# Sliding-window grouped-query attention and channel-mix feed-forward with residual normalisation

A Trainium2 kernel in raw Bass for eight cores, and a series of changes to it. Each change is traced through the code, then its result is given.

Each core handles 2048 rows in bf16 and writes one unrolled program per engine over numbered slots `n`; only semaphore counts order the engines against each other. The tensor engine computes scores into `psc`, the attention output into `po`, and every projection, FFN product and transpose of its own as a unit in one of three rotating `pm` banks, and a unit waits until the unit three places earlier has been evacuated. Scalar does the exponentials, squares and its share of the evacuations, vector the maxima, the normalisation, the remaining evacuations and the token-shift mixing, and gpsimd most of the loads and the small layer-norm arithmetic. Sync issues the transposing DMAs, among them `y_transpose`, which fills the two halves of `yT` from the normalised attention rows. The buffers `bufx` and `bufq` first hold inputs and query weights and are later reused for `xr`, `xk`, `kact` and `th`.

## The inputs

The reference program's inputs, by name, type and shape, before any split over the cores:

~~~text
L0_attn_x: float32 [4, 4096, 1024]
L0_attn_Wq: float32 [1024, 1024]
L0_attn_bq: float32 [1024]
L0_attn_Wk: float32 [1024, 128]
L0_attn_bk: float32 [128]
L0_attn_Wv: float32 [1024, 128]
L0_attn_bv: float32 [128]
L0_attn_Wo: float32 [1024, 1024]
L0_attn_bo: float32 [1024]
L0_ffn_W_r: float32 [1024, 1024]
L0_ffn_W_k: float32 [1024, 1024]
L0_ffn_W_v: float32 [1024, 1024]
L0_ffn_mu_r: float32 [1024]
L0_ffn_mu_k: float32 [1024]
~~~

## The kernel

This version passes the check below.

~~~python
import numpy as np
import concourse.bass as bass
import concourse.mybir as mybir
from concourse.bass_utils import run_bass_kernel_spmd
from contextlib import ExitStack
F32 = mybir.dt.float32
BF16 = mybir.dt.bfloat16
AF = mybir.ActivationFunctionType
ALU = mybir.AluOpType
D = 1024
KC = 8
B_ = 4
S = 4096
T = 2048
NT = 17
NB = 33
NKEY = 19
XC = 192 + T + 128
NP = 4 * NB
NH = 8
F0 = 54
FP = 14
NSLOT = F0 + FP * NH + 6
BIG = 1.0e30
XW = (512, 512, 512, 512, 320)
QLO = (128, 0, 0, 0, 0)
QHI = (512, 512, 512, 512, 192)
GSLOT = (None, 4, 20, 32, 44)
BT = 18
def plan_units():
    units, slot_units = [], {n: [] for n in range(-1, NSLOT)}
    def put(n, u):
        slot_units[n].append(len(units))
        units.append(u)
    put(-1, ("K", 0, 0))
    for dc in range(3):
        put(-1, ("q", 0, dc))
    todo = {0: [("q", 0, 3), ("q", 0, 4)], 1: [("q", 0, 5), ("q", 0, 6)], 2: [("q", 0, 7), ("V", 0, 0)]}
    todo.update({3: [("W", 0, 0)], 4: [("W", 0, 1)]})
    for g in range(1, 5):
        free = [n for n in range(GSLOT[g], NSLOT) if n not in (15, 16, 18, 19)]
        us = [("K", g, 0), ("V", g, 0), ("W", g, 0), ("W", g, 1)] + [("q", g, dc) for dc in range(8)]
        for n, u in zip(free, us):
            todo.setdefault(n, []).append(u)
    ffn = [("k", j) for j in range(4)] + [(a, t, nh) for a in "rv" for t in range(2) for nh in range(2)]
    for n in range(NSLOT):
        for u in todo.get(n, ()):
            put(n, u)
        tau, i = divmod(n - 10, 8)
        if 1 <= tau < NT and i in (0, 1):
            put(n, ("o", tau, i))
        if n in (15, 16):
            put(n, ("o", 0, n - 15))
        b, i = divmod(n - 2, 4)
        if 0 <= b < BT and n > 2:
            if n == 3:
                put(n, ("T", 0, 0))
            put(n, ("Tt"[i % 2], b, i // 2))
        h, f = divmod(n - F0, FP)
        if 0 <= h < NH and f < 12:
            u = ffn[f]
            put(n, ("k", h, u[1]) if u[0] == "k" else (u[0], 2 * h + u[1], u[2]))
    return units, slot_units
UNITS, SLOT = plan_units()
INDEX = {u: k for k, u in enumerate(UNITS)}
def plan_rows():
    used, sq1, y, sq2, fin = set(), [], [], [], []
    def place(n):
        while n in used and n < NP:
            n += 1
        used.add(n)
        return n
    tau = r = 0
    while tau < NT or r < 2 * NH:
        first = 17 if tau == 0 else 8 * tau + 12
        second = F0 + FP * (r // 2) + 11 + 2 * (r % 2)
        if r == 2 * NH or (tau < NT and first <= second):
            sq1.append(place(first))
            y.append(place(sq1[-1] + 2))
            tau += 1
        else:
            sq2.append(place(second))
            fin.append(place(sq2[-1] + 2))
            r += 1
    return sq1, y, sq2, fin
SQ1, YOUT, SQ2, FIN = plan_rows()
def plan_y():
    slots = {}
    for tau in range(NT):
        h = max(tau - 1, 0) // 2
        free = F0 + FP * (h - 1) - 9 if h >= 1 else 0
        slots.setdefault(max(YOUT[tau] + 1, free), []).append(tau)
    return slots
YT = plan_y()
BY_ACT = "KVqkrT"
ACT_COUNT, DVE_COUNT = [], []
for _u in UNITS:
    ACT_COUNT.append((ACT_COUNT[-1] if ACT_COUNT else 0) + (_u[0] in BY_ACT))
    DVE_COUNT.append((DVE_COUNT[-1] if DVE_COUNT else 0) + (_u[0] not in BY_ACT))
def build_nc():
    nc = bass.Bass("TRN2", target_bir_lowering=False)
    st = ExitStack()
    def dram(name, shape, kind="ExternalInput"):
        return nc.dram_tensor(name, shape, F32, kind=kind)
    def sb(name, shape, dt=BF16):
        return st.enter_context(nc.sbuf_tensor(name, shape, dt))
    def sem(name):
        return st.enter_context(nc.semaphore(name))
    xt_in = [dram("xt%d" % g, [4, 128, 2, XW[g]]) for g in range(5)]
    xres = dram("xres", [NT * 128, D])
    wq_in = dram("wq", [4, 128, KC, 256])
    wk_in = dram("wk", [128, KC, 128])
    wv_in = dram("wv", [128, KC, 128])
    wo_in = dram("wo", [KC, 128, D])
    wr_in = dram("wr", [KC, 128, D])
    wkf_in = dram("wkf", [KC, 128, D])
    wvf_in = dram("wvf", [KC, 128, D])
    cols_in = dram("cols", [128, 32])
    bo_in = dram("bo", [128, D])
    mask_in = dram("mask", [128, 2, 64])
    ident_in = dram("ident", [128, 256])
    out = dram("out", [T, D], "ExternalOutput")
    bufx = sb("bufx", [128, 2, KC, 512])
    bufq = sb("bufq", [128, KC, D])
    w16k = sb("w16k", [128, KC, 128])
    w16v = sb("w16v", [128, KC, 128])
    w16o = sb("w16o", [128, KC, D])
    w16r = sb("w16r", [128, KC, D])
    w16kf = sb("w16kf", [128, KC, D])
    w16vf = sb("w16vf", [128, KC, D])
    qy = sb("qy", [128, NT, 8, 128])
    k16 = sb("k16", [128, XC])
    vt = sb("vt", [128, 64 + XC + 64])
    v16 = sb("v16", [128, 2, NKEY, 128])
    p16 = sb("p16", [128, 2, 2, 2, 2, 320])
    pt = sb("pt", [128, 2, 2, 2, 5, 128])
    ao = sb("ao", [128, 2, 8, 128])
    zx = sb("zx", [128, 2, D], F32)
    yT = sb("yT", [128, 2, KC, 272])
    zb = sb("zb", [128, 2, D], F32)
    junk = sb("junk", [128, D])
    mask = sb("mask_s", [128, 2, 64])
    ident = sb("ident_s", [128, 256])
    cols = sb("cols_s", [128, 32], F32)
    bkm = sb("bkm", [128, 4], F32)
    nmax = sb("nmax", [128, 4, 2], F32)
    sall = sb("sall", [128, 2, 8], F32)
    rall = sb("rall", [128, 2, 8], F32)
    st1 = sb("st1", [128, 2, 12], F32)
    st2 = sb("st2", [128, 2, 12], F32)
    mhalf = sb("mhalf", [128, 1], F32)
    psc = st.enter_context(nc.psum_tensor("psc", [128, 4, 512], F32))
    po = st.enter_context(nc.psum_tensor("po", [128, 512], F32))
    pm = st.enter_context(nc.psum_tensor("pm", [128, 3, 512], F32))
    pm16 = pm[:, :, :].bitcast(BF16)
    xt = bufx
    krelu = vt[:, 0:1024].rearrange("p (a b) -> p a b", b=512)
    wq = [bufq[:, 2 * j:2 * j + 2, :].rearrange("p a (b c) -> p (a b) c", c=256) for j in range(4)]
    rows64, eye = ident[:, 0:128], ident[:, 128:256]
    qb = qy[:, :, :, :].rearrange("p t a b -> p (t a b)").rearrange("p (s a b) -> p s a b", a=8, b=64)
    xr = [bufx[:, 1 - h, 0:4, :].rearrange("p a (b c) -> p (a b) c", c=256) for h in range(2)]
    xk = [bufx[:, 1 - h, 4:8, :].rearrange("p a (b c) -> p (a b) c", c=256) for h in range(2)]
    kact = [bufq[:, 2 * h:2 * h + 2, :].rearrange("p a (b c) -> p (a b) c", c=256) for h in range(2)]
    th = [bufq[:, 4 + 2 * h:6 + 2 * h, :].bitcast(F32).rearrange("p a b -> p (a b)") for h in range(2)]
    bq_s, bk_s, bv_s = cols[:, 0:8], cols[:, 8:9], cols[:, 9:10]
    m_lo, m_hi = cols[:, 10:11], cols[:, 11:12]
    mur_s, muk_s = cols[:, 12:20], cols[:, 20:28]
    d_cols, d_mask, d_ident = sem("d_cols"), sem("d_mask"), sem("d_ident")
    d_bo = [sem("d_bo%d" % j) for j in range(2)]
    d_wk, d_wv, d_wo = sem("d_wk"), sem("d_wv"), sem("d_wo")
    d_wr, d_wkf, d_wvf = sem("d_wr"), sem("d_wkf"), sem("d_wvf")
    d_wq = [sem("d_wq%d" % j) for j in range(4)]
    d_xt = [sem("d_xt%d" % g) for g in range(5)]
    d_xres = [sem("d_xres%d" % j) for j in range(2)]
    d_out = [sem("d_out%d" % j) for j in range(2)]
    d_pt = [[sem("d_pt%d%d" % (r, j)) for j in range(2)] for r in range(2)]
    d_yT = [sem("d_yT%d" % j) for j in range(2)]
    s_qk, s_mm, s_av, s_lo = sem("s_qk"), sem("s_mm"), sem("s_av"), sem("s_lo")
    s_cst, s_mx, s_rc, s_nm = sem("s_cst"), sem("s_mx"), sem("s_rc"), sem("s_nm")
    s_ed, s_z2, s_pc, s_d, s_xk = sem("s_ed"), sem("s_z2"), sem("s_pc"), sem("s_d"), sem("s_xk")
    s_ka, s_xr = sem("s_ka"), sem("s_xr")
    s_ex, s_ea, s_ao, s_sq1 = sem("s_ex"), sem("s_ea"), sem("s_ao"), sem("s_sq1")
    s_y, s_sq2, s_o = sem("s_y"), sem("s_sq2"), sem("s_o")
    s_p, s_ln1, s_ln2 = sem("s_p"), sem("s_ln1"), sem("s_ln2")
    def key_group(b):
        return min((64 * b + 319) // 512, 4)
    def value_group(b):
        return min((b // 2 + 2 + b % 2) // 4, 4)
    def tensor(e):
        def qk(n):
            b, j = divmod(n, 4)
            if j == 0:
                e.wait_ge(s_ea, ACT_COUNT[INDEX[("K", key_group(b), 0)]])
            if b % 8 == 6 or b == 0:
                e.wait_ge(s_ea, ACT_COUNT[INDEX[("q", (b + 2) // 8, 2 * j + 1)]])
            if n >= 2:
                e.wait_ge(s_ex, n - 1)
            for g in range(2):
                e.matmul(psc[:, 2 * (n % 2) + g, 0:320],
                         qb[64 * g:64 * g + 64, b + 1, 2 * j:2 * j + 2, :],
                         k16[64 * g:64 * g + 64, 64 * b:64 * b + 320],
                         start=True, stop=False)
            for g in range(2):
                edges = psc[:, 2 * (n % 2) + g, 0:320].rearrange("p (c w) -> p c w", w=64)[:, 0:5:4, :]
                mm = e.matmul(edges, rows64[64 * g:64 * g + 64, :], mask[64 * g:64 * g + 64, :, :],
                              start=False, stop=True)
            mm.then_inc(s_qk, 1)
        def unit(u):
            kind, a, b = UNITS[u]
            bank = u % 3
            if u >= 3:
                if UNITS[u - 3][0] in BY_ACT:
                    e.wait_ge(s_ea, ACT_COUNT[u - 3])
                else:
                    e.wait_ge(s_ed, DVE_COUNT[u - 3])
            if kind in "Tt":
                g = "Tt".index(kind)
                if kind == "T":
                    e.wait_ge(s_nm, 2 * a + b + 1)
                src = p16[:, a % 2, b, g, :, :].rearrange("p s w -> p (s w)")
                for c in range(5):
                    mm = e.transpose(pm16[:, bank, 128 * c:128 * c + 128], src[:, 128 * c:128 * c + 128], eye)
            elif kind == "W":
                e.wait_ge(s_ea, ACT_COUNT[INDEX[("V", a, 0)]])
                if a == 0:
                    e.wait_ge(s_cst, 1)
                for c in range(-(-XW[a] // 128)):
                    lo = 512 * a + 64 - 64 * b + 128 * c
                    mm = e.transpose(pm16[:, bank, 128 * c:128 * c + 128], vt[:, lo:lo + 128], eye)
            elif kind in "KV":
                w, w_sem = (w16k, d_wk) if kind == "K" else (w16v, d_wv)
                if kind == "K":
                    e.wait_ge(d_xt[a], 64)
                if a == 0:
                    e.wait_ge(w_sem, 16)
                for kc in range(KC):
                    mm = e.matmul(pm[:, bank, 0:XW[a]], w[:, kc, :], xt[:, a % 2, kc, 0:XW[a]],
                                  start=(kc == 0), stop=(kc == KC - 1))
            elif kind == "q":
                if a == 0 and b % 2 == 0:
                    e.wait_ge(d_wq[b // 2], 16)
                for kc in range(KC):
                    mm = e.matmul(pm[:, bank, 0:QHI[a] - QLO[a]],
                                  wq[b // 2][:, kc, 128 * (b % 2):128 * (b % 2) + 128],
                                  xt[:, a % 2, kc, QLO[a]:QHI[a]],
                                  start=(kc == 0), stop=(kc == KC - 1))
            elif kind == "o":
                if b == 0:
                    e.wait_ge(s_ao, 2 * a + 1)
                if a == 0 and b == 0:
                    e.wait_ge(s_cst, 1)
                if a == 0 and b == 0:
                    e.wait_ge(d_wo, 128)
                for kc in range(KC):
                    mm = e.matmul(pm[:, bank, :], ao[:, a % 2, kc, :], w16o[:, kc, 512 * b:512 * b + 512],
                                  start=(kc == 0), stop=(kc == KC - 1))
            elif kind == "k":
                if b == 0:
                    e.wait_ge(s_xk, 8 * a + 8)
                if a == 0 and b == 0:
                    e.wait_ge(d_wkf, 128)
                for j in range(2):
                    dc = 2 * b + j
                    for kc in range(KC):
                        mm = e.matmul(pm[:, bank, 256 * j:256 * j + 256],
                                      w16kf[:, kc, 128 * dc:128 * dc + 128],
                                      xk[a % 2][:, kc, :],
                                      start=(kc == 0), stop=(kc == KC - 1))
            elif kind == "r":
                if a % 2 == 0 and b == 0:
                    e.wait_ge(s_xr, 8 * (a // 2) + 8)
                if a == 0 and b == 0:
                    e.wait_ge(d_wr, 128)
                for kc in range(KC):
                    mm = e.matmul(pm[:, bank, :],
                                  xr[(a // 2) % 2][:, kc, 128 * (a % 2):128 * (a % 2) + 128],
                                  w16r[:, kc, 512 * b:512 * b + 512],
                                  start=(kc == 0), stop=(kc == KC - 1))
            else:
                if a % 2 == 0 and b == 0:
                    e.wait_ge(s_ka, 4 * (a // 2) + 4)
                if a == 0 and b == 0:
                    e.wait_ge(d_wvf, 128)
                for kc in range(KC):
                    mm = e.matmul(pm[:, bank, :],
                                  kact[(a // 2) % 2][:, kc, 128 * (a % 2):128 * (a % 2) + 128],
                                  w16vf[:, kc, 512 * b:512 * b + 512],
                                  start=(kc == 0), stop=(kc == KC - 1))
            mm.then_inc(s_mm, 1)
        def av(b):
            r, k = b % 2, b // 2
            if b < BT:
                e.wait_ge(s_ea, ACT_COUNT[INDEX[("T", b, 1)]])
                e.wait_ge(s_ed, DVE_COUNT[INDEX[("t", b, 1)]])
            else:
                e.wait_ge(d_pt[r][0], 16 * ((b - BT) // 2 + 1))
                e.wait_ge(d_pt[r][1], 16 * ((b - BT) // 2 + 1))
            e.wait_ge(s_ed, DVE_COUNT[INDEX[("W", value_group(b), 1)]])
            if b >= 1:
                e.wait_ge(s_ao, b)
            even = [(0, 64, 2, k + r + 2), (0, 128, 0, k + r), (0, 128, 1, k + r + 1)]
            odd = [(0, 128, 3, k + 1), (0, 128, 4, k + 2), (64, 128, 2, k)]
            for kind, parts in enumerate((even, odd)):
                for m, (lo, hi, c, vc) in enumerate(parts):
                    if lo == 64:
                        e.wait_ge(s_lo, b + 1)
                    for g in range(2):
                        mm = e.matmul(po[64 * g:64 * g + 64, :].rearrange("p (s k q) -> p k s q", k=2, q=128)[:, kind, :, :],
                                      v16[lo:hi, (b + kind) % 2, vc, 64 * g:64 * g + 64],
                                      pt[lo:hi, r, :, g, c, :],
                                      start=(m == 0), stop=(m == 2),
                                      tile_position=(lo, 64 * g), skip_group_check=True)
                    if hi == 64:
                        mm.then_inc(s_lo, 1)
            mm.then_inc(s_av, 1)
        for u in SLOT[-1]:
            unit(u)
        e.wait_ge(d_mask, 16)
        e.wait_ge(d_ident, 16)
        qk(0)
        for n in range(NSLOT):
            if n < 3:
                for u in SLOT[n]:
                    unit(u)
            if n + 1 < NP:
                qk(n + 1)
            if n >= 3:
                for u in SLOT[n]:
                    unit(u)
            b, i = divmod(n - 7, 4)
            if 0 <= b < NB and i == 0:
                av(b)
    def scalar(e):
        e.add_instruction(mybir.InstLoadActFuncSet(
            name=nc.get_next_instruction_name(), act_func_set_id=0, ins=[], outs=[]))
        def exp_step(n):
            b, j = divmod(n, 4)
            e.wait_ge(s_mx, n + 1)
            if 2 <= b < BT + 2 and j % 2 == 0:
                e.wait_ge(s_mm, INDEX[("t", b - 2, j // 2)] + 1)
            if b >= BT + 2 and j % 2 == 0:
                e.wait_ge(d_pt[b % 2][j // 2], 16 * ((b - BT) // 2))
            for g in range(2):
                a = e.activation(p16[:, b % 2, j // 2, g, j % 2, :], psc[:, 2 * (n % 2) + g, 0:320], AF.Exp,
                                 bias=nmax[:, n % 4, g:g + 1],
                                 accum_out=sall[:, b % 2, 2 * j + g:2 * j + g + 1])
            a.then_inc(s_ex, 1)
        def evac(u):
            kind, a, b = UNITS[u]
            if kind not in BY_ACT:
                return
            src = pm[:, u % 3, :]
            e.wait_ge(s_mm, u + 1)
            if kind == "T":
                if a >= 2:
                    e.wait_ge(s_av, a - 1)
                e.activation(pt[:, a % 2, b, 0, :, :], pm16[:, u % 3, 0:640].rearrange("p (c q) -> p c q", q=128),
                             AF.Copy).then_inc(s_ea, 1)
            elif kind in "KV":
                if a == 0 and kind == "K":
                    e.wait_ge(s_cst, 1)
                if kind == "K":
                    dst = k16[:, 512 * a:512 * a + XW[a]]
                else:
                    dst = vt[:, 64 + 512 * a:64 + 512 * a + XW[a]]
                bias = bk_s if kind == "K" else bv_s
                edge = bkm[:, 0:2] if kind == "K" else bkm[:, 2:4]
                if a == 0:
                    e.activation(dst[:, 0:192], src[:, 0:192], AF.Identity, bias=edge[:, 0:1])
                    e.activation(dst[:, 192:512], src[:, 192:512], AF.Identity,
                                 bias=bias).then_inc(s_ea, 1)
                elif a == 4:
                    e.activation(dst[:, 0:192], src[:, 0:192], AF.Identity, bias=bias)
                    e.activation(dst[:, 192:320], src[:, 192:320], AF.Identity,
                                 bias=edge[:, 1:2]).then_inc(s_ea, 1)
                else:
                    e.activation(dst, src, AF.Identity, bias=bias).then_inc(s_ea, 1)
            elif kind == "q":
                w = QHI[a] - QLO[a]
                b0 = (512 * a + QLO[a] - 128) // 64
                e.activation(qb[:, b0 + 1:b0 + 1 + w // 64, b, :],
                             src[:, 0:w].rearrange("p (t c) -> p t c", c=64),
                             AF.Identity, bias=bq_s[:, b:b + 1]).then_inc(s_ea, 1)
            elif kind == "k":
                if a == 0 and b == 0:
                    e.wait_ge(s_mm, INDEX[("W", 1, 1)] + 1)
                if 4 * a + b >= 2:
                    e.wait_ge(s_ka, 4 * a + b - 1)
                e.activation(krelu[:, b % 2, :], src, AF.Relu).then_inc(s_ea, 1)
            else:
                if a >= 2 and b == 0:
                    e.wait_ge(s_ed, DVE_COUNT[INDEX[("v", a - 2, 1)]])
                e.activation(th[a % 2][:, 512 * b:512 * b + 512], src, AF.Tanh,
                             scale=0.5).then_inc(s_ea, 1)
        def ao_out(b):
            tau, half = divmod(b + 1, 2)
            e.wait_ge(s_av, b + 1)
            if tau >= 2 and half == 0:
                e.wait_ge(s_mm, INDEX[("o", tau - 2, 1)] + 1)
            e.activation(ao[:, tau % 2, :, 64 * half:64 * half + 64],
                         po[:, :].rearrange("p (a q) -> p a q", q=64), AF.Copy).then_inc(s_ao, 1)
        def square(u):
            kind, a, b = UNITS[u]
            if kind != "k":
                return
            e.wait_ge(s_ea, ACT_COUNT[u])
            if a >= 2 and b == 0:
                e.wait_ge(s_mm, INDEX[("v", 2 * (a - 2) + 1, 1)] + 1)
            e.activation(kact[a % 2][:, 2 * b:2 * b + 2, :],
                         krelu[:, b % 2, :].rearrange("p (a b) -> p a b", b=256),
                         AF.Square).then_inc(s_ka, 1)
        def squares_1(tau):
            before = sum(1 for m in SQ2 if m < SQ1[tau])
            e.wait_ge(s_ed, DVE_COUNT[INDEX[("o", tau, 1)]])
            if tau >= 1:
                e.wait_ge(s_sq1, tau)
            if before >= 1:
                e.wait_ge(s_sq2, before)
            if tau >= 2:
                e.wait_ge(s_ln1, tau - 1)
            e.activation(junk[:, :], zx[:, tau % 2, :], AF.Square,
                         accum_out=st1[:, tau % 2, 2:3]).then_inc(s_sq1, 1)
        def rows_y(tau):
            e.wait_ge(s_ln1, tau + 1)
            e.activation(qy[:, tau, :, :].rearrange("p a b -> p (a b)"), zx[:, tau % 2, :],
                         AF.Identity, scale=st1[:, tau % 2, 8:9],
                         bias=st1[:, tau % 2, 9:10]).then_inc(s_y, 1)
        def squares_2(r):
            before = sum(1 for m in SQ1 if m <= SQ2[r])
            e.wait_ge(s_z2, r + 1)
            e.wait_ge(s_sq1, before)
            if r >= 1:
                e.wait_ge(s_sq2, r)
            if r >= 2:
                e.wait_ge(s_ln2, r - 1)
            e.activation(junk[:, :], zb[:, r % 2, :], AF.Square,
                         accum_out=st2[:, r % 2, 2:3]).then_inc(s_sq2, 1)
        def rows_out(r):
            e.wait_ge(s_ln2, r + 1)
            e.activation(zb[:, r % 2, :], zb[:, r % 2, :], AF.Identity,
                         scale=st2[:, r % 2, 8:9], bias=st2[:, r % 2, 9:10]).then_inc(s_o, 1)
        for u in SLOT[-1]:
            evac(u)
        exp_step(0)
        for n in range(NSLOT):
            if n < 3:
                for u in SLOT[n]:
                    evac(u)
            if n + 1 < NP:
                exp_step(n + 1)
            for u in SLOT[n - 1]:
                square(u)
            b, i = divmod(n - 8, 4)
            if 0 <= b < NB and i == 0:
                ao_out(b)
            if n in SQ1:
                squares_1(SQ1.index(n))
            if n in YOUT:
                rows_y(YOUT.index(n))
            if n in SQ2:
                squares_2(SQ2.index(n))
            if n in FIN:
                rows_out(FIN.index(n))
            if n >= 3:
                for u in SLOT[n]:
                    evac(u)
    def vector(e):
        e.memset(vt[:, 0:64], 0.0)
        e.memset(vt[:, 64 + XC:128 + XC], 0.0)
        e.memset(ao[:, 0, :, 0:64], 0.0)
        e.memset(mhalf[:, :], -0.5)
        e.wait_ge(d_cols, 16)
        e.tensor_tensor(bkm[:, 0:1], bk_s, m_lo, ALU.mult)
        e.tensor_tensor(bkm[:, 1:2], bk_s, m_hi, ALU.mult)
        e.tensor_tensor(bkm[:, 2:3], bv_s, m_lo, ALU.mult)
        e.tensor_tensor(bkm[:, 3:4], bv_s, m_hi, ALU.mult).then_inc(s_cst, 1)
        def max_step(n):
            e.wait_ge(s_qk, n + 1)
            e.tensor_reduce(nmax[:, n % 4, :], psc[:, 2 * (n % 2):2 * (n % 2) + 2, 0:320],
                            mybir.AxisListType.X, ALU.max, negate=True).then_inc(s_mx, 1)
        def normalise(b, pair):
            e.wait_ge(s_ex, 4 * b + 2 * pair + 2)
            e.reciprocal(rall[:, b % 2, 4 * pair:4 * pair + 4],
                         sall[:, b % 2, 4 * pair:4 * pair + 4]).then_inc(s_rc, 1)
            e.wait_ge(s_rc, 2 * b + pair + 1)
            for j in range(2):
                for g in range(2):
                    part = p16[:, b % 2, pair, g, j, :]
                    r = 4 * pair + 2 * j + g
                    t = e.tensor_scalar(part, part, rall[:, b % 2, r:r + 1], None, ALU.mult)
            t.then_inc(s_nm, 1)
        def evac(u):
            kind, a, b = UNITS[u]
            if kind in BY_ACT:
                return
            src = pm[:, u % 3, :]
            e.wait_ge(s_mm, u + 1)
            if kind == "t":
                if a >= 2:
                    e.wait_ge(s_av, a - 1)
                e.tensor_copy(pt[:, a % 2, b, 1, :, :],
                              pm16[:, u % 3, 0:640].rearrange("p (c q) -> p c q", q=128)).then_inc(s_ed, 1)
            elif kind == "W":
                chunks = -(-XW[a] // 128)
                e.tensor_copy(v16[:, b, 4 * a:4 * a + chunks, :],
                              pm16[:, u % 3, 0:128 * chunks].rearrange("p (c q) -> p c q", q=128)).then_inc(s_ed, 1)
            elif kind == "o":
                z = zx[:, a % 2, 512 * b:512 * b + 512]
                if b == 0:
                    e.wait_ge(d_xres[a % 2], 16 * (a // 2 + 1))
                    if a >= 2:
                        e.wait_ge(s_ln1, a - 1)
                e.scalar_tensor_tensor(z, src, 1.0, z, ALU.mult, ALU.add,
                                       accum_out=st1[:, a % 2, b:b + 1]).then_inc(s_ed, 1)
            else:
                e.wait_ge(s_ea, ACT_COUNT[INDEX[("r", a, b)]])
                if a >= 2 and b == 0:
                    e.wait_ge(d_out[a % 2], 16 * (a // 2))
                e.scalar_tensor_tensor(zb[:, a % 2, 512 * b:512 * b + 512],
                                       th[a % 2][:, 512 * b:512 * b + 512], 1.0, src,
                                       ALU.add, ALU.mult).then_inc(s_ed, 1)
        def second_sum(r):
            e.wait_ge(s_ed, DVE_COUNT[INDEX[("v", r, 1)]])
            if r >= 2:
                e.wait_ge(s_ln2, r - 1)
            e.scalar_tensor_tensor(zb[:, r % 2, :], zb[:, r % 2, :], 0.5,
                                   qy[:, r + 1, :, :].rearrange("p a b -> p (a b)"),
                                   ALU.mult, ALU.add,
                                   accum_out=st2[:, r % 2, 0:1]).then_inc(s_z2, 1)
        def shift_diff(h):
            par = h % 2
            e.wait_ge(d_yT[par], 16 * (2 * (h // 2) + 2 + par))
            if h == 0:
                e.wait_ge(d_yT[1], 16)
            if h < 2:
                e.wait_ge(s_mm, INDEX[("q", 3 + h, 7)] + 1)
            e.tensor_copy(yT[:, par, :, 15:16], yT[:, 1 - par, :, 271:272]).then_inc(s_pc, 1)
            if h >= 2:
                e.wait_ge(s_mm, INDEX[("r", 2 * (h - 2) + 1, 1)] + 1)
            e.wait_ge(s_pc, h + 1)
            e.tensor_tensor(xr[par][:, :, :], yT[:, par, :, 16:272], yT[:, par, :, 15:271],
                            ALU.subtract).then_inc(s_d, 1)
        def mix_k(h, c):
            par = h % 2
            if c == 0:
                e.wait_ge(s_d, h + 1)
            e.scalar_tensor_tensor(xk[par][:, c, :], xr[par][:, c, :], muk_s[:, c:c + 1],
                                   yT[:, par, c, 15:271], ALU.mult, ALU.add).then_inc(s_xk, 1)
        def mix_r(h, c):
            par = h % 2
            e.scalar_tensor_tensor(xr[par][:, c, :], xr[par][:, c, :], mur_s[:, c:c + 1],
                                   yT[:, par, c, 15:271], ALU.mult, ALU.add).then_inc(s_xr, 1)
        max_step(0)
        for n in range(NSLOT):
            if n + 1 < NP:
                max_step(n + 1)
            b, i = divmod(n - 1, 4)
            if 0 <= b < NB and i in (0, 2):
                normalise(b, i // 2)
            for u in SLOT[n - 1]:
                if UNITS[u][0] == "v" and UNITS[u][2] == 1:
                    second_sum(UNITS[u][1])
            h, c = divmod(n - F0 + 10, FP)
            if 0 <= h < NH and c < 8:
                if c == 0:
                    shift_diff(h)
                mix_k(h, c)
            h, i = divmod(n - F0 + 2, FP)
            if 0 <= h < NH and i < 6:
                for c in ((0, 1), (2, 3), (4,), (5,), (6,), (7,))[i]:
                    mix_r(h, c)
            for u in SLOT[n]:
                evac(u)
    def gpsimd(e):
        def x_piece(g, j):
            e.dma_start(xt[:, g % 2, 2 * j:2 * j + 2, 0:XW[g]], xt_in[g].ap()[j]).then_inc(d_xt[g], 16)
        def wq_piece(j):
            e.dma_start(wq[j], wq_in.ap()[j]).then_inc(d_wq[j], 16)
        def add_xres(tau):
            e.wait_ge(d_bo[tau % 2], 16 * (tau // 2 + 1))
            e.dma_start(zx[:, tau % 2, :], xres.ap()[128 * tau:128 * tau + 128, :],
                        accum_op=ALU.add).then_inc(d_xres[tau % 2], 16)
        def wo_piece(c):
            e.dma_start(w16o[:, c, :], wo_in.ap()[c]).then_inc(d_wo, 16)
        e.dma_start(w16k[:, :, :], wk_in.ap()).then_inc(d_wk, 16)
        for j in range(4):
            x_piece(0, j)
        e.wait_ge(d_wk, 16)
        wq_piece(0)
        e.dma_start(mask[:, :, :], mask_in.ap()).then_inc(d_mask, 16)
        e.dma_start(ident[:, :], ident_in.ap()).then_inc(d_ident, 16)
        wq_piece(1)
        e.wait_ge(d_xt[0], 64)
        wq_piece(2)
        e.wait_ge(d_wq[0], 16)
        wq_piece(3)
        e.wait_ge(d_wq[1], 16)
        e.dma_start(w16v[:, :, :], wv_in.ap()).then_inc(d_wv, 16)
        for j in range(4):
            x_piece(1, j)
        e.wait_ge(d_wq[2], 16)
        for c in range(2):
            wo_piece(c)
        e.wait_ge(d_wq[3], 16)
        for c in range(2, 5):
            wo_piece(c)
        e.wait_ge(d_xt[1], 64)
        for c in range(5, 8):
            wo_piece(c)
        for j in range(2):
            add_xres(j)
        def small(ins, s=s_p):
            nonlocal n_p
            n_p += 1
            ins.then_inc(s, 1)
            e.wait_ge(s_p, n_p)
        n_p = 0
        def layer_norm(stat, two, masked, done):
            total = stat[:, 0:1]
            if two:
                small(e.tensor_tensor(stat[:, 3:4], stat[:, 0:1], stat[:, 1:2], ALU.add))
                total = stat[:, 3:4]
            small(e.tensor_scalar(stat[:, 4:5], total, -1.0 / D, 0.0, ALU.mult, ALU.add))
            small(e.tensor_tensor(stat[:, 5:6], stat[:, 4:5], stat[:, 4:5], ALU.mult))
            small(e.tensor_scalar(stat[:, 6:7], stat[:, 2:3], 1.0 / D, 1e-5, ALU.mult, ALU.add))
            small(e.tensor_tensor(stat[:, 7:8], stat[:, 6:7], stat[:, 5:6], ALU.subtract))
            if masked:
                small(e.tensor_tensor(stat[:, 10:11], stat[:, 7:8], mhalf[:, :], ALU.pow))
                small(e.tensor_tensor(stat[:, 8:9], stat[:, 10:11], m_lo, ALU.mult))
            else:
                small(e.tensor_tensor(stat[:, 8:9], stat[:, 7:8], mhalf[:, :], ALU.pow))
            e.tensor_tensor(stat[:, 9:10], stat[:, 4:5], stat[:, 8:9], ALU.mult).then_inc(done, 1)
        e.wait_ge(s_cst, 1)
        for n in range(NSLOT):
            if n - 1 in SQ1:
                tau = SQ1.index(n - 1)
                e.wait_ge(s_sq1, tau + 1)
                layer_norm(st1[:, tau % 2, :], True, tau == 0, s_ln1)
            if n - 6 in YOUT[:NT - 2]:
                add_xres(YOUT.index(n - 6) + 2)
            piece = 3 * (n // 4 - 2) + n % 4 if n >= 8 and n % 4 < 3 else -1
            if 0 <= piece < 36:
                e.wait_ge(s_ex, n)
            if 0 <= piece < 4:
                if piece == 0:
                    e.wait_ge(s_mm, INDEX[("q", 0, 7)] + 1)
                x_piece(2, piece)
            if 4 <= piece < 9:
                e.dma_start(w16kf[:, piece - 4, :], wkf_in.ap()[piece - 4]).then_inc(d_wkf, 16)
            if 9 <= piece < 13:
                if piece == 9:
                    e.wait_ge(s_mm, INDEX[("q", 1, 7)] + 1)
                x_piece(3, piece - 9)
            if 13 <= piece < 16:
                e.dma_start(w16kf[:, piece - 8, :], wkf_in.ap()[piece - 8]).then_inc(d_wkf, 16)
            if 16 <= piece < 19:
                e.dma_start(w16r[:, piece - 16, :], wr_in.ap()[piece - 16]).then_inc(d_wr, 16)
            if 19 <= piece < 23:
                if piece == 19:
                    e.wait_ge(s_mm, INDEX[("q", 2, 7)] + 1)
                x_piece(4, piece - 19)
            if 23 <= piece < 28:
                e.dma_start(w16r[:, piece - 20, :], wr_in.ap()[piece - 20]).then_inc(d_wr, 16)
            if 28 <= piece < 36:
                e.dma_start(w16vf[:, piece - 28, :], wvf_in.ap()[piece - 28]).then_inc(d_wvf, 16)
            if n - 1 in SQ2:
                r = SQ2.index(n - 1)
                e.wait_ge(s_sq2, r + 1)
                layer_norm(st2[:, r % 2, :], False, False, s_ln2)
    def sync(e):
        e.dma_start(cols[:, :], cols_in.ap()).then_inc(d_cols, 16)
        e.wait_ge(d_xt[1], 64)
        for j in range(2):
            e.dma_start(zx[:, j, :], bo_in.ap()).then_inc(d_bo[j], 16)
        def p_transpose(b, pair):
            r = b % 2
            e.wait_ge(s_nm, 2 * b + pair + 1)
            e.wait_ge(s_av, b - 1)
            if b >= BT + 2:
                e.wait_ge(d_pt[r][pair], 16 * ((b - BT) // 2))
            e.dma_start(pt[:, r, pair, :, :, :].rearrange("p g c q -> p (g c) q"),
                        p16[:, r, pair, :, :, :].rearrange("p g s w -> p (g s w)"),
                        transpose=True).then_inc(d_pt[r][pair], 16)
        def y_transpose(tau, par, col, before):
            e.wait_ge(s_y, tau + 1)
            if before >= 1:
                e.wait_ge(d_yT[par], 16 * before)
            e.dma_start(yT[:, par, :, 16 + col:144 + col], qy[:, tau, :, :],
                        transpose=True).then_inc(d_yT[par], 16)
        for n in range(NSLOT):
            b, j = divmod(n - 1, 4)
            if BT <= b < NB and j in (0, 2):
                p_transpose(b, j // 2)
            for tau in YT.get(n, ()):
                if tau == 0:
                    y_transpose(0, 1, 128, 0)
                    continue
                h, half = divmod(tau - 1, 2)
                par = h % 2
                if half == 0 and h >= 1:
                    e.wait_ge(s_pc, h)
                y_transpose(tau, par, 128 * half, 2 * (h // 2) + par + half)
            if n - 1 in YOUT[:NT - 2]:
                tau = YOUT.index(n - 1)
                e.wait_ge(s_y, tau + 1)
                e.dma_start(zx[:, tau % 2, :], bo_in.ap()).then_inc(d_bo[tau % 2], 16)
            if n - 1 in FIN:
                r = FIN.index(n - 1)
                e.wait_ge(s_o, r + 1)
                if r >= 2:
                    e.wait_ge(d_out[r % 2], 16 * (r // 2))
                e.dma_start(out.ap()[128 * r:128 * r + 128, :], zb[:, r % 2, :]) \
                    .then_inc(d_out[r % 2], 16)
        e.wait_ge(d_out[0], 16 * NH)
        e.wait_ge(d_out[1], 16 * NH)
    with nc.Block() as block:
        @block.sync
        def _(e):
            sync(e)
        @block.gpsimd
        def _(e):
            gpsimd(e)
        @block.tensor
        def _(e):
            tensor(e)
        @block.scalar
        def _(e):
            scalar(e)
        @block.vector
        def _(e):
            vector(e)
    st.close()
    nc.finalize()
    return nc
_NC_CACHE = None
def _get_nc():
    global _NC_CACHE
    if _NC_CACHE is None:
        _NC_CACHE = build_nc()
    return _NC_CACHE
def _by_chunks(w):
    return np.ascontiguousarray(w.reshape(KC, 128, w.shape[1]))
def _rows_first(w):
    n = w.shape[1]
    return np.ascontiguousarray(w.reshape(KC, 128, n).transpose(1, 0, 2))
def _host_inputs(L0_attn_x, L0_attn_Wq, L0_attn_bq, L0_attn_Wk, L0_attn_bk,
                 L0_attn_Wv, L0_attn_bv, L0_attn_Wo, L0_attn_bo,
                 L0_ffn_W_r, L0_ffn_W_k, L0_ffn_W_v, L0_ffn_mu_r, L0_ffn_mu_k):
    x = np.ascontiguousarray(np.asarray(L0_attn_x, dtype=np.float32))
    heads = np.array([h for i in range(8) for h in (i, 8 + i)])
    order = (heads[:, None] * 64 + np.arange(64)[None, :]).reshape(-1)
    wq = _rows_first(np.asarray(L0_attn_Wq, np.float32)[:, order])
    r = np.arange(128)[:, None] % 64
    w = np.arange(64)[None, :]
    mask = np.stack([np.where(w >= r, 0.0, -BIG), np.where(w < r, 0.0, -BIG)], 1).astype(np.float32)
    shared = dict(
        wq=np.ascontiguousarray(wq.reshape(128, KC, 4, 256).transpose(2, 0, 1, 3)),
        wk=_rows_first(np.asarray(L0_attn_Wk, np.float32)),
        wv=_rows_first(np.asarray(L0_attn_Wv, np.float32)),
        wo=_by_chunks(np.asarray(L0_attn_Wo, np.float32)[order, :]),
        wr=_by_chunks(np.asarray(L0_ffn_W_r, np.float32).T),
        wkf=_by_chunks(np.asarray(L0_ffn_W_k, np.float32).T),
        wvf=_by_chunks(np.asarray(L0_ffn_W_v, np.float32).T),
        bo=np.ascontiguousarray(np.tile(np.asarray(L0_attn_bo, np.float32).reshape(1, D), (128, 1))),
        mask=mask,
        ident=np.concatenate([np.tile(np.eye(64, dtype=np.float32), (2, 2)),
                              np.eye(128, dtype=np.float32)], 1),
    )
    bq = np.asarray(L0_attn_bq, np.float32)[order].reshape(8, 128).T
    in_maps = []
    for core in range(8):
        b, h = divmod(core, 2)
        t0 = h * T
        lo = t0 - 192
        xp = np.zeros((XC, D), dtype=np.float32)
        s_lo, s_hi = max(lo, 0), min(lo + XC, S)
        xp[s_lo - lo:s_hi - lo, :] = x[b, s_lo:s_hi, :]
        xT = np.ascontiguousarray(xp.T).reshape(KC, 128, XC).transpose(1, 0, 2)
        cols = np.zeros((128, 32), dtype=np.float32)
        cols[:, 0:8] = bq
        cols[:, 8] = np.asarray(L0_attn_bk, np.float32)
        cols[:, 9] = np.asarray(L0_attn_bv, np.float32)
        cols[:, 10] = 0.0 if h == 0 else 1.0
        cols[:, 11] = 1.0 if h == 0 else 0.0
        cols[:, 12:20] = np.asarray(L0_ffn_mu_r, np.float32).reshape(8, 128).T
        cols[:, 20:28] = np.asarray(L0_ffn_mu_k, np.float32).reshape(8, 128).T
        m = dict(shared)
        for g in range(5):
            xg = xT[:, :, 512 * g:512 * g + XW[g]].reshape(128, 4, 2, XW[g])
            m["xt%d" % g] = np.ascontiguousarray(xg.transpose(1, 0, 2, 3))
        m["xres"] = np.ascontiguousarray(xp[64:64 + NT * 128, :])
        m["cols"] = cols
        in_maps.append(m)
    return in_maps
def kernel(**inputs):
    in_maps = _host_inputs(**inputs)
    nc = _get_nc()
    res = run_bass_kernel_spmd(nc, in_maps, core_ids=list(range(8)))
    full = np.empty((B_, S, D), dtype=np.float32)
    for core in range(8):
        b, h = divmod(core, 2)
        full[b, h * T:(h + 1) * T, :] = np.asarray(res.results[core]["out"])
    return full
~~~

## The check

Each version is built for the chip and then run in the instruction-level simulator with its race detector on. The run must end, and the outputs must be finite and agree with the reference within bounds. A version can fail by a data race (a PSUM bank conflict among them), a semaphore race, a deadlock, NaN or inf, wrong values, a read of memory that it has not written, or a refusal by the build. The simulator fills memory that was never written with NaN and refuses most reads of bytes that still belong to an earlier tile.

## Change 1, to the kernel above

~~~diff
--- before.py
+++ after.py
@@ -546,10 +546,6 @@
                 e.wait_ge(s_d, h + 1)
             e.scalar_tensor_tensor(xk[par][:, c, :], xr[par][:, c, :], muk_s[:, c:c + 1],
                                    yT[:, par, c, 15:271], ALU.mult, ALU.add).then_inc(s_xk, 1)
-        def mix_r(h, c):
-            par = h % 2
-            e.scalar_tensor_tensor(xr[par][:, c, :], xr[par][:, c, :], mur_s[:, c:c + 1],
-                                   yT[:, par, c, 15:271], ALU.mult, ALU.add).then_inc(s_xr, 1)
         max_step(0)
         for n in range(NSLOT):
             if n + 1 < NP:
@@ -565,10 +561,6 @@
                 if c == 0:
                     shift_diff(h)
                 mix_k(h, c)
-            h, i = divmod(n - F0 + 2, FP)
-            if 0 <= h < NH and i < 6:
-                for c in ((0, 1), (2, 3), (4,), (5,), (6,), (7,))[i]:
-                    mix_r(h, c)
             for u in SLOT[n]:
                 evac(u)
     def gpsimd(e):
@@ -630,6 +622,11 @@
             else:
                 small(e.tensor_tensor(stat[:, 8:9], stat[:, 7:8], mhalf[:, :], ALU.pow))
             e.tensor_tensor(stat[:, 9:10], stat[:, 4:5], stat[:, 8:9], ALU.mult).then_inc(done, 1)
+        def mix_r(h, c):
+            par = h % 2
+            e.wait_ge(s_xk, 8 * h + c + 1)
+            small(e.tensor_scalar(xr[par][:, c, :], xr[par][:, c, :], mur_s[:, c:c + 1], None, ALU.mult))
+            e.tensor_tensor(xr[par][:, c, :], xr[par][:, c, :], yT[:, par, c, 15:271], ALU.add).then_inc(s_xr, 1)
         e.wait_ge(s_cst, 1)
         for n in range(NSLOT):
             if n - 1 in SQ1:
@@ -663,6 +660,9 @@
                 e.dma_start(w16r[:, piece - 20, :], wr_in.ap()[piece - 20]).then_inc(d_wr, 16)
             if 28 <= piece < 36:
                 e.dma_start(w16vf[:, piece - 28, :], wvf_in.ap()[piece - 28]).then_inc(d_wvf, 16)
+            h, c = divmod(n - F0 + 6, FP)
+            if 0 <= h < NH and c < 8:
+                mix_r(h, c)
             if n - 1 in SQ2:
                 r = SQ2.index(n - 1)
                 e.wait_ge(s_sq2, r + 1)
@@ -699,6 +699,8 @@
                 par = h % 2
                 if half == 0 and h >= 1:
                     e.wait_ge(s_pc, h)
+                if half == 0 and h >= 2:
+                    e.wait_ge(s_xr, 8 * h - 8)
                 y_transpose(tau, par, 128 * half, 2 * (h // 2) + par + half)
             if n - 1 in YOUT[:NT - 2]:
                 tau = YOUT.index(n - 1)
~~~

The change moves mix_r from the vector engine to gpsimd, splits it into an in-place multiply and an add, and adds an s_xr wait before y_transpose. Two things are to be checked: whether the s_xk wait puts mix_k's read of each xr chunk before its overwrite, and whether the s_xr wait holds y_transpose until mix_r has read that half of yT.

On vector, `mix_k(h, c)` reads `xr[par][:, c, :]` and adds one to `s_xk` when it completes. The calls run h by h, c from 0 to 7, on a strict FIFO queue, so `mix_k(h, c)` makes increment 8h + c + 1. Gpsimd's `e.wait_ge(s_xk, 8 * h + c + 1)` stands before the in-place `tensor_scalar`, so the read is over first. `small` then waits on `s_p` before the `tensor_tensor` reads the product.

That `tensor_tensor` reads `yT[:, par, c, 15:271]` and carries the `s_xr` increment. Block h is transposed into half h % 2, whose previous `mix_r` readers are the calls of block h - 2. They bring `s_xr` to 8(h - 2) + 8 = 8h - 8, the count awaited at `half == 0`; the block's second transpose follows that wait on the same queue. Column 15 is rewritten by `shift_diff(h)` only after its `d_yT` wait, hence after these transposes.

`mix_r(h-2, 7)` sits in gpsimd slot 55 + 14(h - 2), after `mix_k(h-2, 7)` in vector slot 51 + 14(h - 2). Sync waits no earlier than slot 59 + 14(h - 2), so no circle forms.

Verdict: it passes the check.

Result: the version passed the check.

## Change 2, on top of change 1

~~~diff
--- before.py
+++ after.py
@@ -149,6 +149,7 @@
     st1 = sb("st1", [128, 2, 12], F32)
     st2 = sb("st2", [128, 2, 12], F32)
     mhalf = sb("mhalf", [128, 1], F32)
+    part = sb("part", [128, 256], F32)
     psc = st.enter_context(nc.psum_tensor("psc", [128, 4, 512], F32))
     po = st.enter_context(nc.psum_tensor("po", [128, 512], F32))
     pm = st.enter_context(nc.psum_tensor("pm", [128, 3, 512], F32))
@@ -625,8 +626,10 @@
         def mix_r(h, c):
             par = h % 2
             e.wait_ge(s_xk, 8 * h + c + 1)
-            small(e.tensor_scalar(xr[par][:, c, :], xr[par][:, c, :], mur_s[:, c:c + 1], None, ALU.mult))
-            e.tensor_tensor(xr[par][:, c, :], xr[par][:, c, :], yT[:, par, c, 15:271], ALU.add).then_inc(s_xr, 1)
+            if 8 * h + c >= 1:
+                e.wait_ge(s_xr, 8 * h + c)
+            small(e.tensor_scalar(part[:, :], xr[par][:, c, :], mur_s[:, c:c + 1], None, ALU.mult))
+            e.tensor_tensor(xr[par][:, c, :], part[:, :], yT[:, par, c, 15:271], ALU.add).then_inc(s_xr, 1)
         e.wait_ge(s_cst, 1)
         for n in range(NSLOT):
             if n - 1 in SQ1:
~~~

The change puts the product in mix_r into a new float32 buffer, part, and makes each mix_r call after the first wait on s_xr. Two things are to be checked: whether part fits in SBUF beside the buffers already allocated, and whether the s_xr count awaited is reached by earlier mix_r calls alone and covers the last read of part.

`part` is `[128, 256]` in F32, 1,024 bytes per partition. The tensors already allocated take 209,652 bytes: 65,536 for the four D-wide weights, 34,816 for `qy`, 16,384 each for `bufx` and `bufq`, and 76,532 for the rest. The sum is 210,676 bytes. The Trainium skill's page "SBUF — State Buffer" gives about 208 KiB usable per partition, 212,992 bytes, so `part` fits. The name `part` inside `normalise` is local to that function and does not touch the new buffer.

Only the `tensor_tensor` of `mix_r` increments `s_xr`, and it is also the only reader of `part`. Gpsimd calls `mix_r` at most once per slot, h by h and c from 0 to 7, so exactly 8h + c calls precede `mix_r(h, c)`. The wait `e.wait_ge(s_xr, 8 * h + c)` therefore needs every one of them complete, including the last read, and nothing issued later.

Within one call, `small` waits on `s_p` for the `tensor_scalar` before the `tensor_tensor` reads `part`. Both directions are ordered.

Verdict: it passes the check.

Result: the version passed the check.

## Change 3, on top of change 2

~~~diff
--- before.py
+++ after.py
@@ -626,8 +626,6 @@
         def mix_r(h, c):
             par = h % 2
             e.wait_ge(s_xk, 8 * h + c + 1)
-            if 8 * h + c >= 1:
-                e.wait_ge(s_xr, 8 * h + c)
             small(e.tensor_scalar(part[:, :], xr[par][:, c, :], mur_s[:, c:c + 1], None, ALU.mult))
             e.tensor_tensor(xr[par][:, c, :], part[:, :], yT[:, par, c, 15:271], ALU.add).then_inc(s_xr, 1)
         e.wait_ge(s_cst, 1)
~~~

The change removes from mix_r the s_xr wait that preceded each write of part. Two things are to be checked: whether the previous call's tensor_tensor is ordered to read part before the next tensor_scalar overwrites it, and whether the s_p wait in small still orders each tensor_scalar's write of part before the tensor_tensor that reads it.

`mix_r(0, 0)` ends with a `tensor_tensor` that reads `part[:, :]` and increments `s_xr`. The next writer is the `tensor_scalar` of `mix_r(0, 1)`, one slot later at n = 49. Between them gpsimd waits for 49 on `s_ex`, starts a `w16vf` load and waits for 2 on `s_xk`. Those counts come from scalar's `exp_step` and vector's `mix_k(0, 1)`, and neither depends on `s_xr`. The last `s_p` value awaited belongs to the first `tensor_scalar`, ahead of the read. Gpsimd is thus known complete only up to that multiply, and the overwrite of `part` is unordered against the read.

The second place holds: `small` increments `s_p` on the `tensor_scalar` and waits for `n_p` before the `tensor_tensor`.

The Trainium skill's "GPSIMD Engine Reference" has each core serve its own 16 partitions and finish its share of one instruction before the next, so a chip would not be harmed. The race detector does not count that order: between two such gpsimd instructions it wants a wait or an explicit drain, and with neither here this pair is a data race.

Verdict: it fails with a data race.

Result: the version failed with a data race.

~~~text
RaceCondition: Single-core race (core 0)
WRITE(part) without proper synchronization with prior op READ(part) which is Pool instruction #103, but this WRITE is only synchronized with Pool instructions through #102.
Prior Instruction I-492 :  PL TensorTensor out=[dt.bfloat16@bufx_set+4096:[[8192, 128], [1, 256]]] in=[dt.float32@part_set:[[256, 128], [1, 256]], dt.bfloat16@yT_set+15:[[4352, 128], [1, 256]]] op=AluOpType.add  update:S[s_xr]++1
[cut]
~~~

## Change 4, on top of change 1

~~~diff
--- before.py
+++ after.py
@@ -18,14 +18,14 @@
 XC = 192 + T + 128
 NP = 4 * NB
 NH = 8
-F0 = 54
-FP = 14
+F0 = 62
+FP = 13
 NSLOT = F0 + FP * NH + 6
 BIG = 1.0e30
 XW = (512, 512, 512, 512, 320)
 QLO = (128, 0, 0, 0, 0)
 QHI = (512, 512, 512, 512, 192)
-GSLOT = (None, 4, 20, 32, 44)
+GSLOT = (None, 8, 24, 36, 48)
 BT = 18
 def plan_units():
     units, slot_units = [], {n: [] for n in range(-1, NSLOT)}
~~~

The change starts the FFN slots later, shortens their period from 14 to 13, and moves each GSLOT entry four slots later. Two things are to be checked: whether tensor can reach q(1,7) and q(2,7) without gpsimd work queued behind the x_piece waits on them, and whether every y_transpose that shift_diff awaits can be issued without later vector work.

`GSLOT[1]` = 8 puts q(1,7) in tensor slot 23. Gpsimd waits for it at piece 9, slot 20, ahead of the norm of tau 1 in slot 21. `rows_y(1)` holds scalar in slot 22 for that norm, but `exp_step(23)` runs before it, so `s_ex` can reach 24 while qk(24) needs 23. q(1,7) reuses the bank of t(4,1), which vector empties in slot 21, so tensor gets through. q(2,7) is in slot 35 against a wait in slot 33; `add_xres(3)`, needed by vector in slot 34, is in gpsimd slot 28, and `rows_y(3)` waits only in slot 38.

`shift_diff(h)` is in vector slot 52 + 13h. Its later transpose, tau = 2h + 2, is in sync slot 31, 53, 66, 80, 95, 111, 127 or 143. For h = 7 both are 143: behind it stand `rows_y(16)` in scalar slot 142, the norm in gpsimd slot 141, `squares_1(16)` in scalar slot 140 and o(16,1) in vector slot 139. Tau 15 needs `shift_diff(6)`, vector slot 130, and `mix_r(5, 7)`, fed by vector slot 124. All precede 143.

Verdict: it passes the check.

Result: the version passed the check.
